# A change to a kernel

A Trainium2 kernel in raw Bass. Each change is traced through the code before it is run; then its result is given, and at the end why.

## The inputs

From the reference program:

~~~python
kernel_name = 'mk_flamingo_gated_d2_seqx_r8_3d5a85'
~~~

The reference program's inputs, by name, type and shape:

~~~text
x: float32 [4, 512, 128]
ctx_1024: float32 [4, 77, 128]
g_xattn: float32 [2]
g_ffn: float32 [2]
L0_xattn_ln_l_w: float32 [128]
L0_xattn_ln_l_b: float32 [128]
L0_xattn_ln_c_w: float32 [128]
L0_xattn_ln_c_b: float32 [128]
L0_xattn_Wq: float32 [128, 1024]
L0_xattn_Wkv: float32 [128, 2048]
L0_xattn_Wo: float32 [1024, 128]
L0_xattn_bo: float32 [128]
L0_ffn_gate_w: float32 [16, 128]
L0_ffn_gate_b: float32 [16]
L0_ffn_We1: float32 [16, 128, 64]
L0_ffn_be1: float32 [16, 64]
L0_ffn_We2: float32 [16, 64, 128]
L0_ffn_be2: float32 [16, 128]
L0_ffn_We3: float32 [16, 128, 64]
L0_ffn_be3: float32 [16, 64]
L0_ffn_ws1: float32 [128, 128]
L0_ffn_bs1: float32 [128]
L0_ffn_ws2: float32 [128, 128]
L0_ffn_bs2: float32 [128]
L0_ffn_ws3: float32 [128, 128]
L0_ffn_bs3: float32 [128]
L1_ffn_Wg: float32 [128, 8]
L1_ffn_alpha: float32 [8]
L1_ffn_ln_w: float32 [8, 128]
L1_ffn_ln_b: float32 [8, 128]
L1_ffn_fc1_w: float32 [8, 128, 512]
L1_ffn_fc1_b: float32 [8, 512]
L1_ffn_fc2_w: float32 [8, 512, 128]
L1_ffn_fc2_b: float32 [8, 128]
~~~

## The kernel

This version passes the check below. Parts that the changes do not touch are left out, as marked.

~~~python
from contextlib import ExitStack
import concourse.bass as bass
from concourse import mybir
ALU = mybir.AluOpType
ACT = mybir.ActivationFunctionType
AX = mybir.AxisListType
F32 = mybir.dt.float32
U32 = mybir.dt.uint32
F32R = mybir.dt.float32r
P = 128
B, N, D = 4, 512, 128
S = 77
W = 16
C = N // W
H, DH = 16, 64
# ... lines 16 to 19 left out
BIG = 1e30
KC = [128] * (HS // 128) + [HS % 128]
SCORE_HEADS = [6, 5, 5]
STEPS = S + C - 1
# ... lines 24 to 30 stand in the diff
I_COLS, I_CT, I_CLT, I_WQ, I_K, I_V, I_A, I_BT, I_B = 0, 1, 2, 3, 5, 13, 21, 37, 53
N_PREP = I_B + 3 * B
BY_ACT = [n < I_A or n % 2 == 0 for n in range(N_PREP)]
def emptied(n):
    acts = sum(BY_ACT[:n + 1])
# ... lines 36 to 38 left out
def build(nc, a, out, stage=9):
    ctx = ExitStack()
    with ctx:
        at = {}
        def sb(name, shape, dt=F32):
            at[name] = (nc.sbuf_base + 31) // 32 * 32
            return ctx.enter_context(nc.sbuf_tensor(name, shape, dt))
        def part(name, region, words, shape):
            return nc.alloc_sbuf_tensor_at(name, shape, F32R, offset=at[region] + 4 * words)
        def sem(name):
            return ctx.enter_context(nc.semaphore(name))
        X = sb("X", [P, W, D])
        Y = sb("Y", [P, W, D])
        Y2 = sb("Y2", [P, W, D])
        T1 = sb("T1", [P, W, P])
        T2 = sb("T2", [P, W, P])
        stats = sb("stats", [P, W, 6])
        lnw = sb("lnw", [P, 13, W])
        eps_col = sb("eps_col", [P, 1])
        unused = sb("unused", [P, 1])
        ident = sb("ident", [P, P])
# ... lines 60 to 64 left out
        tg = sb("tg", [P, 4])
# ... lines 66 to 69 left out
        cn = sb("cn", [S, B, D])
# ... lines 71 to 84 left out
        A = sb("A", [P, B, HS])
        R3 = sb("R3", [P, B * HS])
        BT = R3[:, :].rearrange("p (b n) -> p b n", b=B)
# ... lines 88 to 90 left out
        R4 = sb("R4", [P, len(KC) * N])
        PT = R4[:, :].rearrange("p (k n) -> p k n", k=len(KC))
# ... lines 93 to 178 left out
        base = r3(W, S)
        Bcv = Bc[:, :, :, :].rearrange("p b k d -> p (b k d)")
        Dsk = Bcv[:, 0:STEPS * ROWW].rearrange("p (t w) -> p t w", w=ROWW)
        Rh = Bcv[:, 1900:1900 + (STEPS + 1) * (W + 2)].rearrange("p (t w) -> p t w", w=W + 2)
        MH0 = R3o[0]
        mh = r3(STEPS, ROWW)
        du = R4[:, 0:STEPS * W].rearrange("p (t w) -> p t w", w=W)
        V = R4[:, STEPS * W:2 * STEPS * W].rearrange("p (t w) -> p t w", w=W)
        Vn_flat = base.rearrange("p w i -> p (w i)")
        Vn = Vn_flat.rearrange("p (i w) -> p i w", w=W)
        first = sb("first", [P, 1])
        block_last = sb("block_last", [P, 1])
        jj1 = sb("jj1", [P, W])
        jj2 = sb("jj2", [P, W])
        jrow = sb("jrow", [S, N])
# ... lines 194 to 202 stand in the diff
            return PS[0:parts, k, lo:lo + n]
        Dscr = nc.dram_tensor("Dscr", [P, PADROWS * ROWW], F32, kind="Internal").ap()
        Vscr = nc.dram_tensor("Vscr", [P, STEPS * W], F32, kind="Internal").ap()
        Dskew = bass.AP(Dscr.tensor, (C - 1) * ROWW,
                        [[C * PADROWS * ROWW, B], [(PADROWS - 1) * ROWW, C], [1, STEPS * ROWW]])
        Vskew = bass.AP(Vscr.tensor, 0, [[C * STEPS * W, B], [(STEPS + 1) * W, C], [1, S * W]])
        in_x, in_ctx, in_rows, in_wkv, in_wq, in_wo, in_small, in_e0, in_fc1, in_fc2 = map(sem, [
            "in_x", "in_ctx", "in_rows", "in_wkv", "in_wq", "in_wo", "in_small", "in_e0", "in_fc1", "in_fc2"])
        const0, consts, sel_ready, dve_consts = map(sem, ["const0", "consts", "sel_ready", "dve_consts"])
        ln_math, ln_var, ln_sqrt, ln_shift, ln_dve, ln_act = map(sem, [
            "ln_math", "ln_var", "ln_sqrt", "ln_shift", "ln_dve", "ln_act"])
        t_done, t_evac = map(sem, ["t_done", "t_evac"])
        prep_done, prep_act, prep_dve, misc_act, misc_dve = map(sem, [
            "prep_done", "prep_act", "prep_dve", "misc_act", "misc_dve"])
        lat_slot, b_slot, score_done, exp_done, softmax_step, pt_done, pt_free, pv_done, pv_free = map(sem, [
# ... lines 218 to 224 stand in the diff
        w0_hi, w0_lo, x0_lo_done = map(sem, ["w0_hi", "w0_lo", "x0_lo_done"])
# ... lines 226 to 239 stand in the diff
        N_ROWS_DMA = len(COL)
        N_SMALL = 6
        N_CONSTS = 1 + 4 * B + 3
# ... lines 243 to 253 stand in the diff
                   for w, w_hi, w_lo in ((we1, we1_hi, we1_lo), (we3, we3_hi, we3_lo), (we2, we2_hi, we2_lo))]
        def prep_out(n, copy):
            k = 2 + n % 4
            if n == I_COLS:
                copy(cols[:, 0:NROWS], bank(k, NROWS))
                return copy(cols[:, NROWS:NROWS + E0], bank(k, E0, lo=NROWS))
# ... lines 260 to 267 left out
            if n < I_B:
                dst, h = (A, n - I_A) if n < I_BT else (BT, n - I_BT)
                return copy(dst[:, :, S * h:S * h + S], bank(k, B * S).rearrange("p (b s) -> p b s", b=B))
            b, g = (n - I_B) // 3, (n - I_B) % 3
            src = PS[:, k, :].rearrange("p (k d) -> p k d", k=4)
            if g < 2:
# ... lines 274 to 279 stand in the diff
            for name, src, n in (("ln_l_w", "L0_xattn_ln_l_w", 0), ("ln_l_b", "L0_xattn_ln_l_b", 0),
                                 ("ln_c_w", "L0_xattn_ln_c_w", 0), ("ln_c_b", "L0_xattn_ln_c_b", 0),
                                 ("bo", "L0_xattn_bo", 0), ("bs1", "L0_ffn_bs1", 0), ("bs2", "L0_ffn_bs2", 0),
# ... lines 283 to 285 left out
                v = a[src]
# ... lines 287 to 292 left out
                sp.dma_start(rows[COL[name]:COL[name] + max(n, 1), :], v).then_inc(in_rows, 16)
            sp.dma_start(gate_rows[:, :], a["L0_ffn_gate_w"]).then_inc(in_small, 16)
            sp.dma_start(wq, a["L0_xattn_Wq"]).then_inc(in_wq, 16)
            sp.dma_start(we1[:, :, :], a["L0_ffn_We1"].rearrange("e d i -> d e i")).then_inc(in_e0, 16)
            sp.dma_start(we3[:, :, :], a["L0_ffn_We3"].rearrange("e d i -> d e i")).then_inc(in_e0, 16)
            sp.dma_start(we2[:, :, :], a["L0_ffn_We2"].rearrange("(q e) i d -> (e i) q d", e=2)).then_inc(in_e0, 16)
            for k in (0, LO):
                sp.dma_start(be2[k:k + E0, :], a["L0_ffn_be2"]).then_inc(in_e0, 16)
            sp.dma_start(ws1[:, :], a["L0_ffn_ws1"]).then_inc(in_e0, 16)
            sp.dma_start(ws2[:, :], a["L0_ffn_ws2"]).then_inc(in_e0, 16)
            sp.dma_start(ws3[:, :], a["L0_ffn_ws3"]).then_inc(in_e0, 16)
            sp.wait_ge(prep_done, N_PREP)
            sp.dma_start(fc1, a["L1_ffn_fc1_w"].rearrange("e d f -> d e f")).then_inc(in_fc1, 16)
            sp.dma_start(fc2, a["L1_ffn_fc2_w"].rearrange("e (f i) d -> i e f d", i=P)).then_inc(in_fc2, 16)
            sp.wait_ge(dtw_init, 1)
            sp.dma_start(Dscr[:, 0:(C - 1) * ROWW], bigrow).then_inc(d_stored, 16)
            sp.dma_start(Dscr[:, (C - 1 + S) * ROWW:PADROWS * ROWW], bigrow).then_inc(d_stored, 16)
            sp.wait_ge(cost_sqrt, 1)
            sp.dma_start(Dscr[:, (C - 1) * ROWW:(C - 1 + S) * ROWW],
                         Dt.rearrange("p t w -> p (t w)")).then_inc(d_stored, 16)
            sp.wait_ge(d_stored, 48)
            sp.dma_start(Dsk.rearrange("p t w -> p (t w)"), Dskew).then_inc(d_loaded, 16)
            for n, (lo, hi) in enumerate(CHOICE):
                sp.wait_ge(choice, n + 1)
                sp.dma_start(Vscr[:, lo * W:hi * W], V[:, lo:hi, :].rearrange("p t w -> p (t w)")).then_inc(v_stored, 16)
            sp.wait_ge(v_stored, 16 * len(CHOICE))
            sp.dma_start(Vn_flat, Vskew).then_inc(v_loaded, 16)
            for g in range(4):
                sp.wait_ge(t_evac, 4 * T_OUT + g + 1)
                sp.dma_start(ov[:, 4 * g:4 * g + 4, :], X[:, 4 * g:4 * g + 4, :]).then_inc(stored, 16)
            sp.wait_ge(stored, 64)
        @block.gpsimd
        def _(g):
            g.memset(ident[:, :], 0.0).then_inc(const0, 1)
# ... lines 327 to 329 left out
            g.affine_select(out=ident[:, :], in_=ident[:, :], compare_op=ALU.not_equal, fill=1.0, base=0,
                            pattern=[[-1, P]], channel_multiplier=1).then_inc(consts, 1)
# ... lines 332 to 341 left out
            for b in range(B):
                q = slice(C * b, C * b + C)
                g.wait_ge(consts, 1 + 4 * b)
                g.affine_select(out=first[q, :], in_=first[q, :], compare_op=ALU.not_equal, fill=0.0, base=0,
                                pattern=[[0, 1]], channel_multiplier=1).then_inc(consts, 1)
                g.wait_ge(consts, 2 + 4 * b)
                g.affine_select(out=block_last[q, :], in_=block_last[q, :], compare_op=ALU.not_equal, fill=BIG,
                                base=-(C - 1), pattern=[[0, 1]], channel_multiplier=1).then_inc(consts, 1)
                g.wait_ge(consts, 3 + 4 * b)
                g.iota(jj1[q, :], pattern=[[2, W]], base=1, channel_multiplier=2 * W,
                       allow_small_or_imprecise_dtypes=True).then_inc(consts, 1)
                g.wait_ge(consts, 4 + 4 * b)
# ... lines 354 to 360 stand in the diff
            g.affine_select(out=low[:, :, :], in_=low[:, :, :], compare_op=ALU.is_gt, fill=0.0, base=0,
                            pattern=[[1, 4], [-1, 4]], channel_multiplier=0).then_inc(consts, 1)
            for k in range(2):
# ... lines 364 to 366 left out
                g.affine_select(out=v, in_=v, compare_op=ALU.not_equal, fill=1.0, base=-LO * k,
                                pattern=[[-2, E0 // 2], [-1, 2], [0, F0]], channel_multiplier=1).then_inc(sel_ready, 1)
                g.affine_select(out=sel1_words[:, :, :], in_=sel1_words[:, :, :], compare_op=ALU.not_equal, fill=1.0,
                                base=-LO * k, pattern=[[-1, E1], [0, P]], channel_multiplier=1).then_inc(sel_ready, 1)
# ... lines 371 to 375 left out
            def lat_copy(n, b, j):
                g.tensor_copy(latb[:, j, :].rearrange("p (w c) -> p w c", c=C),
                              T1[:, 4 * j:4 * j + 4, bass.ds(b * C, C)]).then_inc(lat_slot, 1)
            for j in range(4):
                g.wait_ge(t_evac, 4 * T_LAT + j + 1)
# ... lines 381 to 391 left out
            for n, (w, w_hi, w_lo) in enumerate(SPLIT0):
                g.wait_ge(w0_hi, n + 1)
                g.tensor_tensor(w_lo, w, w_hi.bitcast(F32), ALU.subtract).then_inc(w0_lo, 1)
            for k in range(4):
                r = slice(4 * k, 4 * k + 4)
                g.wait_ge(t_evac, 4 * T_E0 + k + 1)
                g.tensor_tensor(x0_lo[:, r, :], T1[:, r, :], x0_hi[:, r, :].bitcast(F32), ALU.subtract).then_inc(x0_lo_done, 1)
            g.wait_ge(be2_split, 2)
            g.wait_ge(sel_ready, 9)
            g.tensor_tensor(be2_lo[0:E0, :], be2[0:E0, :], be2_hi[0:E0, :].bitcast(F32), ALU.subtract).then_inc(be2_split, 1)
            g.wait_ge(b1_done, 1)
# ... lines 403 to 421 stand in the diff
            for e in range(E1):
                g.wait_ge(fc_hi, E1 + e + 1)
                g.tensor_tensor(fc2_lo[:, e, :, :], fc2[:, e, :, :], fc2_hi[:, e, :, :].bitcast(F32),
                                ALU.subtract).then_inc(fc_lo, 1)
            for k in range(4):
                r = slice(4 * k, 4 * k + 4)
                g.wait_ge(t_evac, 4 * T_E1 + k + 1)
                g.tensor_tensor(x1_lo[:, r, :], T2[:, r, :], x1_hi[:, r, :].bitcast(F32), ALU.subtract).then_inc(x1_lo_done, 1)
        @block.vector
        def _(v):
            v.memset(vals[:, S:S + 1], 2.0 * N).then_inc(dve_consts, 1)
# ... lines 433 to 439 left out
            def ln_step(ins):
                ins.then_inc(ln_math, 1)
# ... lines 442 to 444 left out
            def ln_statistics(k, src, n, ready, forms, parts=P):
                for w in range(n):
                    ready(w)
                    ins = v.bn_stats(stats[0:parts, w, :], src[:, w, :])
                ln_step(ins)
                ln_so_far()
                q = lnw[0:parts, :, 0:n]
                st = stats[0:parts, 0:n, :]
                v.tensor_tensor(q[:, 1, :], st[:, :, 1], st[:, :, 4], ALU.subtract)
                v.tensor_tensor(q[:, 0, :], st[:, :, 1], st[:, :, 4], ALU.add)
                ln_step(v.tensor_tensor(q[:, 2, :], st[:, :, 2], st[:, :, 5], ALU.add))
                ln_so_far()
                ln_step(v.scalar_tensor_tensor(out=q[:, 4, :], in0=q[:, 1, :], scalar=0.25, in1=q[:, 1, :],
                                               op0=ALU.mult, op1=ALU.mult))
                v.tensor_scalar(q[:, 3, :], q[:, 0, :], 0.5, None, ALU.mult)
                ln_so_far()
                ln_step(v.scalar_tensor_tensor(out=q[:, 5, :], in0=q[:, 2, :], scalar=1.0 / D, in1=q[:, 4, :],
                                               op0=ALU.mult, op1=ALU.add))
                ln_so_far()
                f = len(forms)
                for i, (scale, shift) in enumerate(forms):
                    ins = v.tensor_scalar(q[:, 6 + i, :], q[:, 5, :], scale, shift, ALU.mult, ALU.add)
                ins.then_inc(ln_var, 1)
                var, root, rstd = q[:, 6:6 + f, :], q[:, 8:8 + f, :], q[:, 10:10 + f, :]
                v.wait_ge(ln_sqrt, k + 1)
                ln_step(v.reciprocal(rstd, root))
                ln_so_far()
                ln_step(v.scalar_tensor_tensor(out=root, in0=rstd, scalar=-0.5, in1=var, op0=ALU.mult, op1=ALU.mult))
                ln_so_far()
                ln_step(v.tensor_tensor(root, root, rstd, ALU.mult))
                ln_so_far()
# ... lines 476 to 490 stand in the diff
                    x4 = X[:, 4 * g:4 * g + 4, :]
                    v.tensor_tensor(x4, bank(g % 2).rearrange("p (w d) -> p w d", w=4), x4, ALU.add).then_inc(t_evac, 1)
            v.wait_ge(in_ctx, 16)
            ln_statistics(LN_CTX, cn[:, :, :], B, lambda w: None, ONE_NORM, S)
# ... lines 495 to 501 stand in the diff
                v.tensor_scalar(T1[:, 4 * g:4 * g + 4, :], bank(g % 2).rearrange("p (w n) -> p w n", w=4),
                                col("ln_l_w"), col("ln_l_b"), ALU.mult, ALU.add).then_inc(t_evac, 1)
            for n in range(I_A, N_PREP):
# ... lines 505 to 508 left out
            v.tensor_tensor(bs2g[:, :], col("bs2"), tg[:, 2:3], ALU.mult).then_inc(misc_dve, 1)
            def softmax(n, j):
# ... lines 511 to 515 left out
                v.tensor_reduce(sums[:, 0, :], eh, AX.X, ALU.add).then_inc(softmax_step, 1)
# ... lines 517 to 519 left out
                v.tensor_tensor(eh, eh, sums[:, 1, :].unsqueeze(2).to_broadcast([P, H, S]), ALU.mult
                                ).then_inc(softmax_step, 1)
            def attention(b, last):
# ... lines 523 to 528 left out
                v.tensor_scalar(T2[:, :, bass.ds(b * C, C)], bank(6).rearrange("p (w c) -> p w c", w=W),
                                col("bo"), tg[:, 0:1], ALU.add, ALU.mult).then_inc(pv_free, 1)
            softmax(0, 0)
            softmax(1, 1)
            with v.Fori(0, B - 1) as b:
                attention(b, False)
# ... lines 535 to 541 stand in the diff
                r[0] += 1
            def so_far():
                v.wait_ge(route, r[0])
            def per_token(x, n):
                return x.unsqueeze(2).to_broadcast([P, W, n])
            def top_two(values, n):
                for w in range(W):
                    ins = v.max(top[:, w, :], values[:, w, :])
                did(ins)
                so_far()
                for w in range(W):
                    ins = v.max_index(topi[:, w, :], top[:, w, :], values[:, w, :])
                did(ins)
# ... lines 555 to 557 left out
                ie = iota_e[:, 0:n].unsqueeze(1).to_broadcast([P, W, n])
# ... lines 559 to 619 left out
            def glu_unit(b, u):
# ... lines 621 to 623 left out
                v.scalar_tensor_tensor(out=glu[:, u % 3, :], in0=bank(3 + u % 3),
                                       scalar=col("be3", u - 1) if u else col("bs3"), in1=silu[:, u % 3, :],
                                       op0=ALU.add, op1=ALU.mult).then_inc(glu0, 1)
            def block0(b, last):
                for u in range(9):
                    if u:
                        v.wait_ge(cb0, 8 * b + u)
                        v.wait_ge(glu0, 9 * b + u + 4)
                        v.tensor_tensor(glu[:, u % 3, :], glu[:, u % 3, :], bank(7), ALU.mult).then_inc(scaled0, 1)
# ... lines 633 to 635 left out
                    v.tensor_tensor(glu_lo[:, u % 3, :], glu[:, u % 3, :], glu_hi[:, u % 3, :].bitcast(F32),
                                    ALU.subtract).then_inc(glu_lo_done, 1)
# ... lines 638 to 640 left out
            block0(B - 1, True)
            add_back(T_X2)
            v.memset(mh[:, :, W:ROWW], BIG)
            v.memset(Rh[:, 0, :], BIG)
# ... lines 645 to 651 stand in the diff
            v.tensor_reduce(bb, Y2[:, :, :], AX.X, ALU.add).then_inc(cost_step, 1)
            v.wait_ge(cost_step, 2)
            v.tensor_tensor(base, aab.unsqueeze(1).to_broadcast([P, W, S]), bb.unsqueeze(2).to_broadcast([P, W, S]),
                            ALU.add).then_inc(cost_step, 1)
            v.wait_ge(cost_step, 3)
            v.tensor_copy(Dt[:, :, W:ROWW], block_last[:, :].unsqueeze(1).to_broadcast([P, S, 1]))
            for k, (lo, hi) in enumerate(COST_BANKS):
                v.wait_ge(cost_mm, k + 1)
                v.scalar_tensor_tensor(out=Dt[:, :, lo:hi].rearrange("p i w -> p w i"),
                                       in0=bank(2 + k, (hi - lo) * S).rearrange("p (w i) -> p w i", i=S), scalar=-2.0,
                                       in1=base[:, lo:hi, :], op0=ALU.mult, op1=ALU.add).then_inc(cost_step, 1)
# ... lines 663 to 667 left out
            shift = [C - 1] + list(range(C - 1))
            for t in range(STEPS):
                if t:
                    v.wait_ge(row_done, t)
                    v.stream_shuffle(Rh[:, t + 1, 0:1], Rh[:, t, W + 1:W + 2], shift)
                v.tensor_tensor(mh[:, t, 0:W], Rh[:, t, 1:1 + W], Rh[:, t, 0:W], ALU.min).then_inc(pre_done, 1)
# ... lines 674 to 679 stand in the diff
            v.wait_ge(v_loaded, 16)
            for n, i in enumerate(range(S - 1, -1, -1)):
                v.scalar_tensor_tensor(out=pick[:, :], in0=jj2[:, :], scalar=vals[:, i + 1:i + 2], in1=Vn[:, i, :],
                                       op0=ALU.is_le, op1=ALU.mult).then_inc(back, 1)
                v.wait_ge(back, 3 * n + 1)
                v.tensor_reduce(pickm[:, :], pick[:, :], AX.X, ALU.max).then_inc(back, 1)
                v.wait_ge(back, 3 * n + 2)
                v.tensor_reduce(vals[:, i:i + 1], pickm[:, :].to_broadcast([P, C]), AX.X, ALU.max,
# ... lines 688 to 704 stand in the diff
            so_far()
            top_two(lg1, E1)
            did(v.tensor_tensor(small[:, 0, :], top[:, :, 1], top[:, :, 0], ALU.subtract))
            v.wait_ge(route_exp, 2)
            did(v.tensor_scalar(small[:, 2, :], small[:, 1, :], 1.0, None, ALU.add))
# ... lines 710 to 712 left out
            did(v.tensor_tensor(small[:, 4, :], small[:, 1, :], small[:, 3, :], ALU.mult))
            so_far()
            v.tensor_tensor(oh1[:, :, 0:E1], oh1[:, :, 0:E1], per_token(small[:, 3, :], E1), ALU.mult)
            did(v.tensor_tensor(oh2[:, :, 0:E1], oh2[:, :, 0:E1], per_token(small[:, 4, :], E1), ALU.mult))
            so_far()
            did(v.tensor_tensor(oh1[:, :, 0:E1], oh1[:, :, 0:E1], oh2[:, :, 0:E1], ALU.add))
            so_far()
            did(v.tensor_tensor(comb[:, :, 0:E1], oh1[:, :, 0:E1],
                                alpha[:, :].unsqueeze(1).to_broadcast([P, W, E1]), ALU.mult))
# ... lines 722 to 728 left out
            def block1(b, last):
                acc = T1[:, bass.ds(4 * b, 4), :].rearrange("p w n -> p (w n)")
                for u in range(3, 35):
                    if not (last and u > 31):
                        gelu_low(b, u)
                    e, step = (u - 4) // 4, u % 4
# ... lines 735 to 754 left out
            for g in range(4):
                v.wait_ge(t_done, 4 * T_OUT + g + 1)
                x4 = X[:, 4 * g:4 * g + 4, :]
                v.scalar_tensor_tensor(out=x4, in0=bank(g % 2).rearrange("p (w d) -> p w d", w=4), scalar=tg[:, 3:4],
                                       in1=x4, op0=ALU.mult, op1=ALU.add).then_inc(t_evac, 1)
        @block.scalar
        def _(s):
            s.dma_start(X[:, :, :], xv).then_inc(in_x, 16)
# ... lines 763 to 773 left out
                return cols[:, COL[name] + k:COL[name] + k + 1]
            s.wait_ge(const0, 3)
            def bring(function):
                s.activation(unused[:, :], eps_col[:, :], function)
# ... lines 778 to 789 stand in the diff
                if BY_ACT[n]:
                    s.wait_ge(prep_done, n + 1)
                    if n == I_CLT:
                        s.wait_ge(prep_act, 1)
                        s.activation(clT, bank(2 + n % 4, B * S), ACT.Identity, bias=col("ln_c_b"),
                                     scale=col("ln_c_w")).then_inc(prep_act, 1)
                    else:
# ... lines 797 to 803 stand in the diff
            s.activation(tg[:, :], gains[:, :], ACT.Tanh).then_inc(misc_act, 1)
            bring(ACT.Exp)
            def exps(n, jj):
                s.wait_ge(pt_done, 3 * n + 3)
                h0 = 0
                for k, nh in enumerate(SCORE_HEADS):
                    s.wait_ge(score_done, 3 * n + k + 1)
                    s.activation(Et[:, jj % 4, h0 * S:(h0 + nh) * S], bank(2 + (3 * jj + k) % 4, nh * S), ACT.Exp,
                                 scale=DH ** -0.5).then_inc(exp_done, 1)
                    h0 += nh
            def weights_out(n, b, j):
                for g in range(3):
# ... lines 816 to 819 left out
                    src = PS[:, (3 * j + g) % 2, :].rearrange("p (k n) -> p k n", k=4)
                    if g < 2:
                        s.activation(PT[:, k0:k0 + 4, P * j:P * j + P], src, ACT.Copy).then_inc(pt_free, 1)
                    else:
                        s.activation(PT[:, 8, P * j:P * j + P], src[:, 0, :], ACT.Copy)
                        s.activation(PT[0:KC[9], 9, P * j:P * j + P], src[0:KC[9], 1, :], ACT.Copy).then_inc(pt_free, 1)
# ... lines 826 to 835 left out
            def t_copy(k, dst):
                for g in range(4):
                    s.wait_ge(t_done, 4 * k + g + 1)
                    s.activation(dst[:, 4 * g:4 * g + 4, :], bank(g % 2).rearrange("p (w n) -> p w n", w=4),
                                 ACT.Copy).then_inc(t_evac, 1)
            s.wait_ge(in_e0, 16 * 8)
            for w, w_hi, _ in SPLIT0:
                s.activation(w_hi, w, ACT.Copy).then_inc(w0_hi, 1)
            s.wait_ge(sel_ready, 9)
            for k in (0, LO):
# ... lines 846 to 852 stand in the diff
                    s.wait_ge(t_done, 4 * k + g + 1)
                    src = bank(g % 2).rearrange("p (w n) -> p w n", w=4)
                    s.activation(full[:, 4 * g:4 * g + 4, :], src, ACT.Copy)
                    s.activation(high[:, 4 * g:4 * g + 4, :], src, ACT.Copy).then_inc(t_evac, 1)
            def comb_high(layer, n):
                for g, k in enumerate(COMB_BANKS):
                    s.wait_ge(combT_done, 4 * layer + g + 1)
                    s.activation(combT[0:n, N * g:N * g + N], bank(k, parts=n), ACT.Copy).then_inc(comb_hi, 1)
            s.wait_ge(b_slot, B)
            t_copy_split(T_E0, T1, x0_hi)
            s.wait_ge(route, 2)
            s.activation(pr, scr, ACT.Exp).then_inc(route_exp, 1)
            bring(ACT.Silu)
            comb_high(0, E0)
            def silu_unit(b, u):
                s.wait_ge(up0, 9 * b + u + 1)
                u = u % 9
                s.activation(silu[:, u % 3, :], bank(u % 3), ACT.Silu,
                             bias=col("be1", u - 1) if u else col("bs1")).then_inc(silu0, 1)
# ... lines 872 to 879 left out
            def block0(b, last):
# ... lines 881 to 887 left out
                s.activation(T2[:, bass.ds(4 * b, 4), :], bank(6).rearrange("p (w n) -> p w n", w=4), ACT.Identity,
                             bias=bs2g[:, :], scale=tg[:, 2:3]).then_inc(acc0, 1)
# ... lines 890 to 894 left out
            glu_high(0, 0)
            with s.Fori(0, B - 1) as b:
                block0(b, False)
# ... lines 898 to 904 stand in the diff
            s.wait_ge(cost_step, 7)
            s.activation(Dt[:, :, 0:W], Dt[:, :, 0:W], ACT.Sqrt).then_inc(cost_sqrt, 1)
            for e in range(E1):
                s.wait_ge(fc1_scaled, e + 1)
                s.activation(fc1_hi[:, e, :], fc1[:, e, :], ACT.Copy).then_inc(fc_hi, 1)
            s.wait_ge(in_fc2, 16)
            s.wait_ge(choice, len(CHOICE))
# ... lines 912 to 925 stand in the diff
            bring(ACT.Gelu_apprx_tanh)
            comb_high(1, E1)
            def gelu_unit(b, u):
# ... lines 929 to 931 left out
                s.activation(gelu[:, u % 4, :], bank(u % 4), ACT.Gelu_apprx_tanh, bias=b1c[:, u:u + 1]).then_inc(gelu1, 1)
# ... lines 933 to 943 left out
        def _(pe):
# ... lines 945 to 948 left out
            def t_set(k, src, ready, after=None):
                for g in range(4):
                    n = 4 * k + g
                    if n > 1:
                        pe.wait_ge(t_evac, n - 1)
                    for w in range(4 * g, 4 * g + 4):
                        ready(w)
                        ins = pe.transpose(bank(g % 2, P, lo=P * (w % 4)), src[:, w, :], ident[:, :])
                    ins.then_inc(t_done, 1)
                    if after and g:
# ... lines 959 to 964 stand in the diff
                def group(g):
                    pe.wait_ge(t_evac, 4 * k + g + 1)
                    for w in range(4 * g, 4 * g + 4):
                        ins = pe.matmul(bank(7, n, lo=n * w), T1[:, w, :], weights, start=True, stop=True)
                    if g == 3:
                        ins.then_inc(logits_done, 1)
                return group
            def transpose_comb(n):
                for g, k in enumerate(COMB_BANKS):
                    for q in range(4):
                        ins = pe.transpose(bank(k, P, n, P * q), comb[:, 4 * g + q, 0:n], ident[:, :])
                    ins.then_inc(combT_done, 1)
# ... lines 977 to 992 left out
            for b in range(B):
                ins = pe.transpose(bank(3, S, lo=S * b), cn[:, b, :], ident[0:S, 0:S])
            ins.then_inc(prep_done, 1)
            pe.wait_ge(ln_dve, B)
            for b in range(B):
                ins = pe.transpose(bank(4, S, lo=S * b), cln[:, b, :], ident[0:S, 0:S])
            ins.then_inc(prep_done, 1)
            pe.wait_ge(in_wq, 16)
            for g in range(2):
                k = item(I_WQ + g)
                for q in range(4):
                    ins = pe.transpose(bank(k, P, lo=P * q), wq[:, P * (4 * g + q):P * (4 * g + q + 1)], ident[:, :])
# ... lines 1005 to 1025 left out
            for b in range(B):
                for g, ks in enumerate(B_GROUPS):
                    k = item(I_B + 3 * b + g)
                    for q in ks:
                        ins = pe.transpose(bank(k, P, KC[q], P * (q % 4)), BT[:, b, P * q:P * q + KC[q]], ident[:, :])
# ... lines 1031 to 1044 left out
            def transpose_weights(n, j):
                pe.wait_ge(softmax_step, 4 * n + 4)
                for g, ks in enumerate(B_GROUPS):
                    pe.wait_ge(pt_free, 3 * n + g + 1)
                    for q in ks:
                        ins = pe.transpose(bank((3 * j + g) % 2, P, KC[q], P * (q % 4)),
                                           Et[:, j, P * q:P * q + KC[q]], ident[:, :])
                    ins.then_inc(pt_done, 1)
            def attention(b, last):
# ... lines 1054 to 1060 left out
                for q, kc in enumerate(KC):
                    ins = pe.matmul(bank(6), Bs[0:kc, q, :], PT[0:kc, q, :], start=(q == 0), stop=(q == len(KC) - 1))
# ... lines 1063 to 1120 left out
            for b in range(B):
                ins = pe.matmul(PS[C * b:C * b + C, 5, 0:S], ones[:, :], csq[:, b, :], start=True, stop=True)
            ins.then_inc(aab_done, 1)
            t_set(T_DTW, Y, normed(LN_DTW))
            pe.wait_ge(t_evac, 4 * T_DTW + 4)
            for k, (lo, hi) in enumerate(COST_BANKS):
                for w in range(lo, hi):
                    for b in range(B):
                        ins = pe.matmul(PS[C * b:C * b + C, 2 + k, S * (w - lo):S * (w - lo) + S],
                                        T1[:, w, C * b:C * b + C], cT[:, b, :], start=True, stop=True)
                ins.then_inc(cost_mm, 1)
            pe.wait_ge(in_fc1, 16)
            for e in range(E1):
                for f in range(4):
                    ins = pe.matmul(bank(7, 1, lo=4 * e + f), fc1[:, e, P * f:P * f + P],
                                    cols[:, COL["ln_b"] + e:COL["ln_b"] + e + 1], start=True, stop=True)
            ins.then_inc(b1_done, 1)
            pe.wait_ge(back, 3 * S)
            pe.wait_ge(dve_consts, 1)
            pe.transpose(bank(2, P, S), vals[:, 0:S], ident[:, :])
# ... lines 1141 to 1151 stand in the diff
                n = 32 * b + u
                if u > 31:
                    b, u = b + 1, u - 32
                e, f = u // 4, slice(P * (u % 4), P * (u % 4) + P)
# ... lines 1156 to 1159 left out
            def block1(b, last):
                for u in range(32):
# ... lines 1162 to 1165 left out
                    if f == 0:
                        pe.matmul(bank(6 + e % 2), sel1[:, e, :], combT[:, bass.ds(b * N, N)],
# ... lines 1168 to 1202 left out
~~~

## The check

Each version is built for the chip and then run in the instruction-level simulator with its race detector on. The run must end, and the outputs must be finite and agree with the reference within bounds. A version can fail by a data race, a semaphore race, a deadlock, NaN or inf, wrong values, a read of memory that it has not written, or a refusal by the build. The simulator fills memory that was never written with NaN and refuses most reads of bytes that still belong to an earlier tile.

## Change 1, to the kernel above

~~~diff
--- before.py
+++ after.py
@@ -24,7 +24,7 @@
 ROWW = W + 1
 PADROWS = S + 2 * (C - 1)
 E_HI, E_LO = 59874.14171519782, 1.670170079024566e-05
-CHOICE = [(0, 27), (27, 54), (54, 81), (81, STEPS)]
+CHOICE = [(0, 32), (32, 64), (64, 92), (92, STEPS)]
 R_COMB0, R_EXP1, R_L1 = 22, 6, 12
 LO = 32
 NROWS = 80
@@ -194,9 +194,10 @@
         vals = sb("vals", [P, S + 1])
         pick = sb("pick", [P, W])
         pickm = sb("pickm", [P, 1])
-        vcol = sb("vcol", [S, 2, P])
+        vcol = sb("vcol", [S, 2, B])
         Mb = R3[0:S, MH0:MH0 + 4 * N].rearrange("p (b n) -> p b n", b=B)
-        mge = R4[0:S, 0:4 * N].rearrange("p (b n) -> p b n", b=B)
+        away = R4[0:S, 0:4 * N].rearrange("p (b n) -> p b n", b=B)
+        span = sb("span", [S, 2, B])
         bigrow = Bcv[:, 4096:4096 + (C - 1) * ROWW]
         PS = ctx.enter_context(nc.psum_tensor("PS", [P, 8, 512], F32))
         def bank(k, n=512, parts=P, lo=0):
@@ -218,7 +219,7 @@
             "lat_slot", "b_slot", "score_done", "exp_done", "softmax_step", "pt_done", "pt_free", "pv_done", "pv_free"])
         logits_done, route, route_exp, combT_done, comb_hi, comb_lo = map(sem, [
             "logits_done", "route", "route_exp", "combT_done", "comb_hi", "comb_lo"])
-        be2_split = sem("be2_split")
+        be2_split, choice_dve = sem("be2_split"), sem("choice_dve")
         b1_done, b1_out, fc1_scaled = map(sem, ["b1_done", "b1_out", "fc1_scaled"])
         up0, silu0, glu0, cb0, scaled0, glu_hi_done, glu_lo_done, down0, acc0 = map(sem, [
             "up0", "silu0", "glu0", "cb0", "scaled0", "glu_hi_done", "glu_lo_done", "down0", "acc0"])
@@ -226,14 +227,15 @@
         fc_hi, fc_lo, x1_lo_done = map(sem, ["fc_hi", "fc_lo", "x1_lo_done"])
         aab_done, cost_mm, cost_step, cost_sqrt, sq_done = map(sem, [
             "aab_done", "cost_mm", "cost_step", "cost_sqrt", "sq_done"])
-        choice_pool, al_evac, vcol_out = map(sem, ["choice_pool", "al_evac", "vcol_out"])
+        choice_pool, al_used, vcol_out, away_done = map(sem, [
+            "choice_pool", "al_used", "vcol_out", "away_done"])
         d_stored, d_loaded, v_stored, v_loaded = map(sem, ["d_stored", "d_loaded", "v_stored", "v_loaded"])
         dtw_init, row_done, pre_done, choice = map(sem, ["dtw_init", "row_done", "pre_done", "choice"])
         back, vcol_done, mask_done, al_done = map(sem, ["back", "vcol_done", "mask_done", "al_done"])
         up1, gelu1, cb1, cbs1, gelu_hi_done, gelu_lo_done, down1, y1_used, acc1 = map(sem, [
             "up1", "gelu1", "cb1", "cbs1", "gelu_hi_done", "gelu_lo_done", "down1", "y1_used", "acc1"])
         stored = sem("stored")
-        T_LAT, T_X1, T_E0, T_X2, T_DTW, T_X3, T_G1, T_E1, T_OUT = range(9)
+        T_LAT, T_X1, T_E0, T_X2, T_DTW, T_G1, T_E1, T_OUT = range(8)
         block = ctx.enter_context(nc.Block())
         xv = a["x"].rearrange("b (c w) d -> (b c) w d", w=W)
         ov = out.rearrange("b (c w) d -> (b c) w d", w=W)
@@ -243,11 +245,13 @@
         COST_BANKS = [(0, 6), (6, 12), (12, 16)]
         B_GROUPS = [range(0, 4), range(4, 8), range(8, 10)]
         COMB_BANKS = [2, 5, 6, 7]
-        LN_CTX, LN_LAT, LN_E0, LN_DTW, LN_G1, LN_E1 = range(6)
+        LN_CTX, LN_LAT, LN_E0, LN_DTW, LN_G1 = range(5)
+        LN_BY_ACT = [w for w in range(W) if w % 3 == 1]
+        LN_BY_DVE = [w for w in range(W) if w % 3 != 1]
         def ln_wait(eng, k, w=W - 1):
-            eng.wait_ge(ln_dve, B + W // 2 * (k - 1) + w // 2 + 1)
+            eng.wait_ge(ln_dve, B + len(LN_BY_DVE) * (k - 1) + sum(q <= w for q in LN_BY_DVE))
             if w > 0:
-                eng.wait_ge(ln_act, W // 2 * (k - 1) + (w + 1) // 2)
+                eng.wait_ge(ln_act, len(LN_BY_ACT) * (k - 1) + sum(q <= w for q in LN_BY_ACT))
         SPLIT0 = [(w[:, :], w_hi[:, :], w_lo[:, :])
                   for w, w_hi, w_lo in ((ws1, ws1_hi, ws1_lo), (ws3, ws3_hi, ws3_lo), (ws2, ws2_hi, ws2_lo))]
         SPLIT0 += [(w[:, :, :], w_hi[:, :, :], w_lo[:, :, :])
@@ -274,6 +278,20 @@
                 return copy(Bc[:, b, 4 * g:4 * g + 4, :], src)
             copy(Bc[:, b, 8, :], src[:, 0, :])
             return copy(Bc[0:KC[9], b, 9, :], src[0:KC[9], 1, :])
+        def choices(eng, n, step, k):
+            lo, hi = CHOICE[n]
+            r = slice(lo, hi)
+            eng.wait_ge(row_done, hi)
+            eng.tensor_tensor(du[:, r, :], Rh[:, r, 1:1 + W], Rh[:, r, 0:W], ALU.subtract).then_inc(step, 1)
+            eng.tensor_tensor(V[:, r, :], Rh[:, lo + 1:hi + 1, 0:W], mh[:, r, 0:W], ALU.subtract).then_inc(step, 1)
+            eng.wait_ge(step, k + 2)
+            eng.tensor_scalar(du[:, r, :], du[:, r, :], 0.0, None, ALU.is_lt).then_inc(step, 1)
+            eng.tensor_scalar(V[:, r, :], V[:, r, :], 0.0, None, ALU.is_ge).then_inc(step, 1)
+            eng.wait_ge(step, k + 4)
+            eng.tensor_tensor(du[:, r, :], du[:, r, :], jj1[:, :].unsqueeze(1).to_broadcast([P, hi - lo, W]),
+                              ALU.add).then_inc(step, 1)
+            eng.wait_ge(step, k + 5)
+            eng.tensor_tensor(V[:, r, :], V[:, r, :], du[:, r, :], ALU.mult).then_inc(choice, 1)
         @block.sync
         def _(sp):
             sp.dma_start(cn[:, :, :], a["ctx_1024"].rearrange("b s d -> s b d")).then_inc(in_ctx, 16)
@@ -354,7 +372,7 @@
                 g.iota(jj2[q, :], pattern=[[2, W]], base=2, channel_multiplier=2 * W,
                        allow_small_or_imprecise_dtypes=True).then_inc(consts, 1)
             g.wait_ge(consts, 1 + 4 * B)
-            g.iota(jrow[:, :], pattern=[[2, N]], base=2, channel_multiplier=0,
+            g.iota(jrow[:, :], pattern=[[4, N]], base=4, channel_multiplier=0,
                    allow_small_or_imprecise_dtypes=True).then_inc(consts, 1)
             g.iota(iota_e[:, :], pattern=[[1, E0]], base=0, channel_multiplier=0,
                    allow_small_or_imprecise_dtypes=True).then_inc(consts, 1)
@@ -403,19 +421,8 @@
             for e in range(E1):
                 g.tensor_scalar(fc1[:, e, :], fc1[:, e, :], cols[:, COL["ln_w"] + e:COL["ln_w"] + e + 1], 1.0,
                                 ALU.mult, ALU.mult).then_inc(fc1_scaled, 1)
-            for n, (lo, hi) in enumerate(CHOICE):
-                g.wait_ge(row_done, hi)
-                r = slice(lo, hi)
-                g.tensor_tensor(du[:, r, :], Rh[:, r, 1:1 + W], Rh[:, r, 0:W], ALU.subtract).then_inc(choice_pool, 1)
-                g.tensor_tensor(V[:, r, :], Rh[:, lo + 1:hi + 1, 0:W], mh[:, r, 0:W], ALU.subtract).then_inc(choice_pool, 1)
-                g.wait_ge(choice_pool, 5 * n + 2)
-                g.tensor_scalar(du[:, r, :], du[:, r, :], 0.0, None, ALU.is_lt).then_inc(choice_pool, 1)
-                g.tensor_scalar(V[:, r, :], V[:, r, :], 0.0, None, ALU.is_ge).then_inc(choice_pool, 1)
-                g.wait_ge(choice_pool, 5 * n + 4)
-                g.tensor_tensor(du[:, r, :], du[:, r, :], jj1[:, :].unsqueeze(1).to_broadcast([P, hi - lo, W]),
-                                ALU.add).then_inc(choice_pool, 1)
-                g.wait_ge(choice_pool, 5 * n + 5)
-                g.tensor_tensor(V[:, r, :], V[:, r, :], du[:, r, :], ALU.mult).then_inc(choice, 1)
+            for n in range(len(CHOICE) - 1):
+                choices(g, n, choice_pool, 5 * n)
             for e in range(E1):
                 g.wait_ge(fc_hi, e + 1)
                 g.tensor_tensor(fc1_lo[:, e, :], fc1[:, e, :], fc1_hi[:, e, :].bitcast(F32), ALU.subtract).then_inc(fc_lo, 1)
@@ -476,15 +483,14 @@
                 ln_step(v.scalar_tensor_tensor(out=rstd, in0=root, scalar=1.5, in1=rstd, op0=ALU.add, op1=ALU.mult))
                 ln_so_far()
             def ln_apply(src, dst, ws, i=0, parts=P):
-                if parts == P:
-                    v.scalar_tensor_tensor(out=lnw[:, 12 if i == 0 else 5, :], in0=lnw[:, 3, :], scalar=-1.0,
-                                           in1=lnw[:, 10 + i, :], op0=ALU.mult, op1=ALU.mult).then_inc(ln_shift, 1)
+                if ws is LN_BY_DVE:
+                    v.scalar_tensor_tensor(out=lnw[:, 12, :], in0=lnw[:, 3, :], scalar=-1.0, in1=lnw[:, 10, :],
+                                           op0=ALU.mult, op1=ALU.mult).then_inc(ln_shift, 1)
                 for w in ws:
                     v.tensor_scalar(dst[:, w, :], src[:, w, :], lnw[0:parts, 3, w:w + 1],
                                     lnw[0:parts, 10 + i, w:w + 1], ALU.subtract, ALU.mult).then_inc(ln_dve, 1)
             ONE_NORM = [(1.0, EPS)]
             TWO_NORMS = [(1.0 + EPS, EPS * EPS)]
-            EVEN = range(0, W, 2)
             def add_back(k):
                 for g in range(4):
                     v.wait_ge(t_done, 4 * k + g + 1)
@@ -495,7 +501,7 @@
             ln_apply(cn[:, :, :], cln, range(B), parts=S)
             v.wait_ge(in_x, 16)
             ln_statistics(LN_LAT, X, W, lambda w: None, TWO_NORMS)
-            ln_apply(X, Y, EVEN)
+            ln_apply(X, Y, LN_BY_DVE)
             v.wait_ge(prep_act, 1)
             for g in range(4):
                 v.wait_ge(t_done, 4 * T_LAT + g + 1)
@@ -535,7 +541,7 @@
             attention(B - 1, True)
             add_back(T_X1)
             ln_statistics(LN_E0, X, W, lambda w: v.wait_ge(t_evac, 4 * T_X1 + w // 4 + 1), ONE_NORM)
-            ln_apply(X, Y, EVEN)
+            ln_apply(X, Y, LN_BY_DVE)
             r = [0]
             def did(ins):
                 ins.then_inc(route, 1)
@@ -645,7 +651,7 @@
             v.memset(Rh[:, 1, 0:1], BIG)
             v.memset(bigrow, BIG).then_inc(dtw_init, 1)
             ln_statistics(LN_DTW, X, W, lambda w: v.wait_ge(t_evac, 4 * T_X2 + w // 4 + 1), ONE_NORM)
-            ln_apply(X, Y, EVEN)
+            ln_apply(X, Y, LN_BY_DVE)
             v.wait_ge(aab_done, 1)
             v.tensor_copy(aab, bank(5, S)).then_inc(cost_step, 1)
             v.wait_ge(sq_done, 1)
@@ -674,6 +680,7 @@
                 v.wait_ge(pre_done, t + 1)
                 v.tensor_tensor_scan(Rh[:, t + 1, 1:2 + W], mh[:, t, :], Dsk[:, t, :],
                                      Rh[:, t + 1, 0:1] if t else first[:, :], ALU.min, ALU.add).then_inc(row_done, 1)
+            choices(v, len(CHOICE) - 1, choice_dve, 0)
             v.wait_ge(b1_done, 1)
             v.tensor_tensor(b1c[:, :], bank(7, 32), cols[:, COL["fc1_b"]:COL["fc1_b"] + 32], ALU.add
                             ).then_inc(b1_out, 1)
@@ -688,17 +695,24 @@
                                 apply_transpose=True).then_inc(back, 1)
                 v.wait_ge(back, 3 * n + 3)
             v.wait_ge(vcol_done, 1)
-            v.tensor_copy(vcol[:, :, :], bank(2, 2 * P, S).rearrange("p (k n) -> p k n", k=2)).then_inc(vcol_out, 1)
+            ends = bank(2, 2 * P, S).rearrange("p (k b c) -> p k b c", k=2, b=B)
+            v.tensor_copy(vcol[:, :, :], ends[:, :, :, 0]).then_inc(vcol_out, 1)
             v.wait_ge(vcol_out, 1)
+            v.scalar_tensor_tensor(out=span[:, 0, :], in0=vcol[:, 0, :], scalar=-1.0, in1=vcol[:, 1, :],
+                                   op0=ALU.mult, op1=ALU.subtract).then_inc(vcol_out, 1)
+            v.tensor_tensor(span[:, 1, :], vcol[:, 1, :], vcol[:, 0, :], ALU.subtract).then_inc(vcol_out, 1)
+            v.wait_ge(vcol_out, 3)
             for b in range(B):
-                v.tensor_scalar(mge[:, b, :], jrow[:, :], vcol[:, 0, C * b:C * b + 1], None, ALU.is_ge).then_inc(vcol_out, 1)
-                v.wait_ge(vcol_out, 2 + b)
-                v.scalar_tensor_tensor(out=Mb[:, b, :], in0=jrow[:, :], scalar=vcol[:, 1, C * b:C * b + 1],
-                                       in1=mge[:, b, :], op0=ALU.is_le, op1=ALU.mult).then_inc(mask_done, 1)
-            add_back(T_X3)
-            ln_statistics(LN_G1, X, W, lambda w: v.wait_ge(t_evac, 4 * T_X3 + w // 4 + 1), ONE_NORM + TWO_NORMS)
-            ln_apply(X, Y, EVEN)
-            ln_apply(X, Y2, EVEN, 1)
+                v.wait_ge(away_done, b + 1)
+                v.tensor_scalar(Mb[:, b, :], away[:, b, :], span[:, 1, b:b + 1], None, ALU.is_le).then_inc(mask_done, 1)
+            for k in range(4):
+                v.wait_ge(al_done, k + 1)
+                x4 = X[:, 4 * k:4 * k + 4, :]
+                v.scalar_tensor_tensor(out=x4, in0=bank(3 + k).rearrange("p (w d) -> p w d", w=4), scalar=tg[:, 1:2],
+                                       in1=x4, op0=ALU.mult, op1=ALU.add).then_inc(al_used, 1)
+            ln_statistics(LN_G1, X, W, lambda w: v.wait_ge(al_used, w // 4 + 1), ONE_NORM + TWO_NORMS)
+            ln_apply(X, Y, LN_BY_DVE)
+            ln_apply(X, Y2, range(W), 1)
             v.wait_ge(logits_done, 2)
             lg1 = scr[:, :, 0:E1]
             did(v.tensor_copy(lg1, bank(7, W * E1).rearrange("p (w e) -> p w e", w=W)))
@@ -778,12 +792,11 @@
             def ln_root(k, f=1, n=W, parts=P):
                 s.wait_ge(ln_var, k + 1)
                 s.activation(lnw[0:parts, 8:8 + f, 0:n], lnw[0:parts, 6:6 + f, 0:n], ACT.Sqrt).then_inc(ln_sqrt, 1)
-            def ln_odd(src, dst, i=0, count=None):
-                s.wait_ge(ln_shift, count)
-                for w in range(1, W, 2):
-                    c = 12 if i == 0 else 5
-                    s.activation(dst[:, w, :], src[:, w, :], ACT.Identity, bias=lnw[:, c, w:w + 1],
-                                 scale=lnw[:, 10 + i, w:w + 1]).then_inc(ln_act, 1)
+            def ln_apply(k, src, dst):
+                s.wait_ge(ln_shift, k)
+                for w in LN_BY_ACT:
+                    s.activation(dst[:, w, :], src[:, w, :], ACT.Identity, bias=lnw[:, 12, w:w + 1],
+                                 scale=lnw[:, 10, w:w + 1]).then_inc(ln_act, 1)
             bring(ACT.Sqrt)
             ln_root(LN_CTX, n=B, parts=S)
             for n in range(N_PREP):
@@ -797,7 +810,7 @@
                         prep_out(n, lambda o, i: s.activation(o, i, ACT.Copy)).then_inc(prep_act, 1)
                 if n == I_CLT:
                     ln_root(LN_LAT)
-                    ln_odd(X, Y, count=1)
+                    ln_apply(LN_LAT, X, Y)
                     s.wait_ge(prep_act, 2)
                     s.activation(csq[:, :, :], cT[:, :, :], ACT.Square).then_inc(misc_act, 1)
             s.wait_ge(in_small, 16 * N_SMALL)
@@ -846,7 +859,7 @@
                 s.activation(be2_hi[k:k + E0, :], be2[k:k + E0, :], ACT.Copy).then_inc(be2_split, 1)
             bring(ACT.Sqrt)
             ln_root(LN_E0)
-            ln_odd(X, Y, count=2)
+            ln_apply(LN_E0, X, Y)
             bring(ACT.Exp)
             def t_copy_split(k, full, high):
                 for g in range(4):
@@ -898,7 +911,7 @@
             block0(B - 1, True)
             bring(ACT.Sqrt)
             ln_root(LN_DTW)
-            ln_odd(X, Y, count=3)
+            ln_apply(LN_DTW, X, Y)
             t_copy(T_DTW, T1)
             ln_wait(s, LN_DTW)
             s.activation(Y2[:, :, :], Y[:, :, :], ACT.Square).then_inc(sq_done, 1)
@@ -912,14 +925,13 @@
             for e in range(E1):
                 s.activation(fc2_hi[:, e, :, :], fc2[:, e, :, :], ACT.Copy).then_inc(fc_hi, 1)
             for b in range(B):
-                s.wait_ge(al_done, b + 1)
-                s.activation(T2[:, :, C * b:C * b + C], bank(3 + b).rearrange("p (c w) -> p w c", w=W), ACT.Identity,
-                             scale=tg[:, 1:2]).then_inc(al_evac, 1)
+                s.wait_ge(vcol_out, 3)
+                s.activation(away[:, b, :], jrow[:, :], ACT.Abs, bias=span[:, 0, b:b + 1]).then_inc(away_done, 1)
+            bring(ACT.Sqrt)
             ln_root(LN_G1, 2)
-            ln_odd(X, Y, count=4)
-            ln_odd(X, Y2, 1, count=5)
+            ln_apply(LN_G1, X, Y)
+            t_copy(T_G1, T1)
             bring(ACT.Exp)
-            t_copy(T_G1, T1)
             t_copy_split(T_E1, T2, x1_hi)
             s.wait_ge(route, R_COMB0 + R_EXP1)
             s.activation(small[:, 1, :], small[:, 0, :], ACT.Exp).then_inc(route_exp, 1)
@@ -959,6 +971,9 @@
                         after(g - 1)
                 if after:
                     after(3)
+            def warm(n):
+                for _ in range(n):
+                    pe.matmul(bank(7, P), ident[:, :], ident[:, :], start=True, stop=True)
             def normed(k):
                 return lambda w: ln_wait(pe, k, w)
             def logits(k, weights, n):
@@ -1141,11 +1156,15 @@
             pe.transpose(bank(2, P, S, P), vals[:, 1:S + 1], ident[:, :]).then_inc(vcol_done, 1)
             for b in range(B):
                 pe.wait_ge(mask_done, b + 1)
-                pe.matmul(bank(3 + b), cn[:, b, :], Mb[:, b, :], start=True, stop=True).then_inc(al_done, 1)
-            pe.wait_ge(al_evac, B)
-            t_set(T_X3, T2, lambda w: None)
+                for w in range(W):
+                    mask = Mb[:, b, :].rearrange("p (c w) -> p c w", w=W)[:, :, w]
+                    ins = pe.matmul(PS[C * b:C * b + C, 3 + w // 4, P * (w % 4):P * (w % 4) + P], mask, cn[:, b, :],
+                                    start=True, stop=True)
+                    if b == B - 1 and w % 4 == 3:
+                        ins.then_inc(al_done, 1)
+            warm(10)
             t_set(T_G1, Y, normed(LN_G1), logits(T_G1, wg1[:, :], E1))
-            t_set(T_E1, Y2, normed(LN_E1))
+            t_set(T_E1, Y2, lambda w: pe.wait_ge(ln_dve, B + 4 * len(LN_BY_DVE) + w + 1))
             pe.wait_ge(fc_lo, 2 * E1)
             pe.wait_ge(x1_lo_done, 4)
             def up_unit1(b, u, before_last=None):
~~~

### Trace

1. Hunks in order.
 - `CHOICE`: rows regrouped as 0-32, 32-64, 64-92, 92-108 (`C` = 32, `STEPS` = 77+32-1 = 108).
 - `vcol` shrinks to [S, 2, B]; `mge` becomes `away` on R4; `span` is new.
 - Semaphores `choice_dve`, `al_used` and `away_done` come in; `al_evac` goes.
 - `T_X3` and `LN_E1` go; the T indices are renumbered.
 - LN is split 11 rows to DVE and 5 to ACT; `ln_wait` is recounted.
 - New `choices(eng, n, step, k)`: Pool takes n = 0..2, DVE takes n = 3, and both increment `choice`.
 - `jrow` becomes 4j+4.
 - DVE `ln_apply` uses lnw row 12 only; Y2 is applied wholly by DVE.
 - DVE masks come from `away` and `span`; X is updated straight from banks 3..6.
 - ACT: `ln_apply`, Abs into `away`, and a reordered `t_copy(T_G1, T1)`.
 - PE: `warm` on bank 7, 64 mask matmuls into banks 3..6, and a new ready wait for T_E1.

2. LN counts. `LN_BY_ACT` = 1,4,7,10,13 (5 rows); `LN_BY_DVE` has 11. For k=1, w=0 the wait is ln_dve >= B+1, with no ACT wait. For w=7 it is B+5 (0,2,3,5,6) and ln_act >= 3 (1,4,7). For k=4, w=15 it is B+33+11 and ln_act >= 20. DVE gives 11 per norm for k = 1..4, so B+44 after Y; Y2 then adds 16. The T_E1 wait, `B + 4 * len(LN_BY_DVE) + w + 1`, therefore names exactly Y2 row w. The counts agree.

3. `ln_shift`: one increment per `ws is LN_BY_DVE` call, at LAT, E0, DTW and G1, giving 1..4. ACT waits `ln_shift, k` with k = 1..4. The Y2 call passes `range(W)` and CTX passes `range(B)`, so neither increments. Row 12 lies outside rows 10-11, which hold the two roots. Closed.

4. Transpose numbering. T_DTW = 4 ends t_evac at 20. T_G1 = 5: group 0 has n = 20 and waits for 19; ACT `t_copy(T_G1, T1)` brings it to 24. T_E1 = 6 reaches 28, and T_OUT = 7 waits on t_done 29..32. The `T_X3` producer, evacuation and `add_back` all went together. No hole remains.

5. Mask arithmetic. `span[0]` = -v0-v1 and `span[1]` = v1-v0. ACT forms |4j+4-v0-v1| and DVE tests <= v1-v0. With m = 2j+2 that is v0 <= m <= v1, the old pair of comparisons. `ends[:, :, :, 0]` takes column C*b, the same column as before. An Abs ACTIVATE with a [S,1] bias is ordinary; the Trainium skill (ScalarE: Activation LUTs) says that abs is filler in every table set.

6. Does `away` overwrite live data? R4 words 0..2047 cover du (0..1727) and the start of V. ACT waits `vcol_out, 3`, which follows `vcol_done`, `back` 3S, `v_loaded`, and the SP wait `v_stored, 16 * len(CHOICE)`. So provided the stores are themselves ordered after the writes of V, `away` is safe. That proviso needs its own step (9).

7. Matmuls. `mask` is [77, 32] with step 16 along n = 16c+w; output is partitions 32b..32b+31, bank 3+w//4, columns 128(w%4). For b=0, w=0 that is bank 3, columns 0-127; for b=3, w=15, bank 6, columns 384-511. Each matmul has start and stop, so has_written clearing costs nothing. al_done reaches 1..4 as b=3 finishes w = 3, 7, 11, 15; PE writes land in issue order. DVE reads bank 3+k after al_done k+1, while PE writes a later bank. The result matches X's (b c), w, d layout.

8. `warm` on bank 7: its last earlier reader is DVE's `b1c` add, before the backtrack and hence before `mask_done`. The following logits use PE too. The DVE-ACT-PE chain vcol_out → away_done → mask_done → al_done → al_used has no cycle.

9. `choice`. Pool runs `for n in range(len(CHOICE) - 1): choices(g, n, choice_pool, 5 * n)`; each call ends `.then_inc(choice, 1)`. DVE runs `choices(v, len(CHOICE) - 1, choice_dve, 0)`, ending with the same `.then_inc(choice, 1)`. The private step counts are sound: 2+2+1 = 5 per call, waits 5n+2, 5n+4, 5n+5 on Pool and 2, 4, 5 on DVE.
 The consumer is SP: `sp.wait_ge(choice, n + 1)` and then a store of `V[:, lo:hi, :]`. First trip: choice >= 1, rows 0-32. Third trip: choice >= 3, rows 64-92. Last: choice >= 4, rows 92-108.
 Question: must Pool's third increment precede DVE's? Pool's n=2 starts on row_done >= 92; DVE's n=3 on row_done >= 108. Both depend only on `row_done`, which DVE makes itself. In its printed recurrence DVE waits on `row_done` and `pre_done`, both its own, and in `choices` on `choice_dve`; no wait on `choice_pool` or `choice` appears. Pool meanwhile has `b1_done` and the `fc1` scaling in front of its calls, so it may lag by any amount.
 A legal order is Pool 1, Pool 2, DVE: choice = 3 while Pool is still working on rows 64-92. SP's `wait_ge(choice, 3)` then passes and the DMA reads V rows 64-92 that Pool has still to multiply by du. Likewise choice >= 1 or 2 can be met by DVE's increment if Pool is late. Only choice >= 4 is unambiguous.
 So the waits for 1, 2 and 3 can be met by different increments. The former code had one engine incrementing in order.

10. Can another line restore the order? The printed SP program stores block n directly after its `choice` wait, with no wait on `choice_pool`. ACT's `s.wait_ge(choice, len(CHOICE))` concerns the total only. DVE's `b1_done` wait comes after its `choices`. Nothing printed closes it.

11. Remaining places. DVE newly reads jj1; its writer raises `consts`, and the DVE wait for that is in left-out lines. jj2 and iota_e have the same source and were already read by DVE. The space change is a shrink (`vcol` loses 248 words per partition row, `span` adds 8). No operand breaks an engine rule: Pool still touches SBUF only.

12. Weighing. Arithmetic, counts, PSUM banks and aliases hold. The one fault is the `choice` semaphore with two unordered incrementers and intermediate waits. Its memory consequence, a DMA reading V rows 64-92 early, is a data race on some schedules; the ambiguous semaphore wait exists on every schedule and is met before the store it guards. The forecast is a semaphore race, with a data race on V as the nearest alternative.

Verdict before the run: it fails with a semaphore race (chance of passing: 6 in 100).

### Result

The version failed with a semaphore race.

~~~text
SemaphoreRace: DVE (I-1650) increments semaphore 178:choice from 3 to 4 and is not ordered after SP (I-117)'s wait for it >= 1, which can be met by Pool (I-330) (incremented it to 1) and also by this update: on hardware the wait may pass after either.
~~~

## Trying a fix

Step 9 found this: I-1650 is the final `choice` increment of DVE's `choices`, I-117 is SP's wait for 1, and I-330 is Pool's first increment. DVE's increment must follow Pool's three; a wait before the last multiply supplies that and keeps the total of 4.

~~~diff
--- before.py
+++ after.py
@@ -292,4 +292,5 @@
                               ALU.add).then_inc(step, 1)
             eng.wait_ge(step, k + 5)
+            eng.wait_ge(choice, n)
             eng.tensor_tensor(V[:, r, :], V[:, r, :], du[:, r, :], ALU.mult).then_inc(choice, 1)
         @block.sync
~~~

DVE now waits for `choice` >= 3, so its increment follows all that SP's waits for 1, 2 and 3 count. Pool waits only for its own earlier 0, 1 or 2. Pool needs `b1_done` and `row_done`, both raised without anything DVE does later, so no cycle is visible. DVE already needed all blocks through `v_loaded`. The remaining risk is a fault hidden behind this one, in the new masks or aliases. Chance of passing: 85 in 100.

The patched version passed the check.

The run confirms that the added wait removes the semaphore race and that no other fault shows; the patched version was not run on a chip. The patch cures the fault: DVE's increment now follows Pool's three. It gives up the overlap of DVE's last multiply, and of the `b1c` add behind it, with Pool's unfinished blocks. On Pool the new wait adds nothing, since its own increments already meet it.

## Why change 1 failed

The rule is the check's own: for a wait on at least a count, an increment that it did not count is safe when ordered after the wait, or after the increments that the wait counted. DVE's increment was ordered after neither.

Before the change Pool alone made all four increments, in order, so no other engine's increment could meet an early wait.

A chip could be harmed (not run): the Trainium skill (Trainium Architecture — The Big Picture) states that engines run in parallel and synchronize only through semaphores, so SP's DMA could store V rows before Pool's final multiply.

The trace in hindsight. The forecast was right, and step 9 decided it, down to a wait for 1 that DVE's increment can meet when Pool is late.

Step 3 is false in "rows 10-11, which hold the two roots": the roots are rows 8 and 9, and rows 10 and 11 hold their reciprocals, `rstd`. Row 12 is free of both, so its conclusion stands.

The early read of V rows 64-92 in steps 9 and 12 was not reported, and the order that the patched version adds rules it out. The passing run reports nothing against the counts of steps 2 and 4 or the proviso of step 6. Step 11 leaves DVE's wait before reading `jj1` to left-out lines.

To carry over. When part of a loop moves to a second engine but keeps the loop's completion semaphore, list every increment and every intermediate wait on it. For each wait, ask whether every increment that it does not count is ordered after the wait, or after the increments that it counts.
